# A change to a kernel

A Trainium2 kernel in Tile for eight cores. Each change is traced through the code before it is run; then its result is given, and at the end why.

## The inputs

From the reference program:

~~~python
kernel_name = 'mk_xattn_seq_d1_seqx_r4_dbc7b7'
~~~

The reference program's inputs, by name, type and shape, before any split over the cores:

~~~text
x: bfloat16 [16, 128, 320]
ctx_2048: bfloat16 [16, 128, 512]
L0_xattn_to_q_w: bfloat16 [320, 320]
L0_xattn_to_k_w: bfloat16 [512, 320]
L0_xattn_to_v_w: bfloat16 [512, 320]
L0_xattn_to_k_object_w: bfloat16 [512, 320]
L0_xattn_to_v_object_w: bfloat16 [512, 320]
L0_xattn_to_k_others_w: bfloat16 [512, 320]
L0_xattn_to_v_others_w: bfloat16 [512, 320]
L0_xattn_to_k_ip_w: bfloat16 [512, 320]
L0_xattn_to_v_ip_w: bfloat16 [512, 320]
L0_xattn_to_out_w: bfloat16 [320, 320]
L0_xattn_to_out_b: bfloat16 [320]
~~~

## The kernel

This version passes the check below.

~~~python
import concourse.bass as bass
from concourse import mybir
from concourse.libnrt import (
    PhysicalAddress,
    get_dma_mask_from_physical,
    logical_to_physical_core_id,
)
BF = mybir.dt.bfloat16
F32 = mybir.dt.float32
I32 = mybir.dt.int32
U32 = mybir.dt.uint32
AF = mybir.ActivationFunctionType
ALU = mybir.AluOpType
AX = mybir.AxisListType
ET = mybir.EngineType
ALL = [list(range(8))]
MESH = ("core_a", "core_b", "hbm")
SAFE = -1.0
LO = [0, 77, 120, 124, 128]
SMALL = ["L0_xattn_to_k_object_w", "L0_xattn_to_k_others_w",
         "L0_xattn_to_v_object_w", "L0_xattn_to_v_others_w"]
def _tiles():
    out = []
    for g in (0, 1):
        out.append([[(j, 2 * g + ii, e, 8 * j + 2 * (2 * g + ii) + e, 4 * j + 2 * ii + e)
                     for j in (0, 1) for e in (0, 1)] for ii in (0, 1)])
    out.append([[(2, 2 + ii, e, 16 + 2 * ii + e, 2 * ii + e) for e in (0, 1)] for ii in (0, 1)])
    return out
TILES = _tiles()
def input_shard_spec():
    spec = {"x": (MESH, None, None)}
    for n in SMALL:
        spec[n] = (None, MESH)
    return spec
def kernel(tc, ins, outs):
    nc = tc.nc
    out = outs[0]
    x, ctx = ins["x"], ins["ctx_2048"]
    W = {k: ins["L0_xattn_" + k] for k in
         ("to_q_w", "to_k_w", "to_v_w", "to_k_ip_w", "to_v_ip_w", "to_out_w", "to_out_b")}
    with tc.manual_schedule(), \
            tc.tile_pool(name="c", bufs=1) as cp, tc.tile_pool(name="w", bufs=4) as wp, \
            tc.tile_pool(name="zs", bufs=4, space=bass.MemoryType.PSUM) as zs, \
            tc.tile_pool(name="zo", bufs=2, space=bass.MemoryType.PSUM) as zo, \
            tc.tile_pool(name="zm", bufs=2, space=bass.MemoryType.PSUM) as zm:
        T = lambda name, shape, dt=BF: cp.tile([128] + shape, dt, name=name)
        S = lambda shape, dt=F32: zs.tile([128] + shape, dt, tag="s", name="s")
        O = lambda shape, dt=F32: zo.tile([128] + shape, dt, tag="o", name="o")
        M = lambda shape, dt=F32: zm.tile([128] + shape, dt, tag="m", name="m")
        ctxs = T("ctxs", [512])
        nc.scalar.dma_start(out=ctxs[:], in_=ctx[:, 77:85, :])
        wsm = T("wsm", [4, 4, 40])
        for m, n in enumerate(SMALL):
            [nc.sync, nc.scalar][m % 2].dma_start(out=wsm[:, m], in_=ins[n].rearrange("(p j) d -> p j d", j=4))
        pid = nc.sync.partition_id()
        ct = T("ct", [2, 512])
        nc.sync.dma_start(out=ct[:], in_=ctx[bass.ds(pid * 2, 2), :, :].rearrange("b t c -> t b c"))
        xs = T("xs", [2, 320])
        nc.scalar.dma_start(out=xs[:], in_=x.rearrange("b t c -> t b c"))
        wq = cp.tile([80, 4, 320], BF, name="wq")
        nc.scalar.dma_start(out=wq[:], in_=W["to_q_w"].rearrange("(p j) d -> p j d", j=4))
        wkt, wki, wvt, wvi = [T(n, [4, 320]) for n in ("to_k_w", "to_k_ip_w", "to_v_w", "to_v_ip_w")]
        def loadw(t, name):
            nc.sync.dma_start(out=t[:], in_=W[name].rearrange("(p j) d -> p j d", j=4))
        loadw(wkt, "to_k_w")
        loadw(wki, "to_k_ip_w")
        warm = T("warm", [1], F32)
        nc.gpsimd.memset(warm[:], 0.0)
        pmf = T("pmf", [128], I32)
        nc.gpsimd.iota(pmf[:], [[-1, 128]], base=0, channel_multiplier=1)
        nc.scalar.activation(warm[:], warm[:], AF.Exp)
        wz = T("wz", [512])
        nc.vector.memset(wz[:].bitcast(U32), 0)
        wps = M([512])
        def spin(n, cols=512):
            for _ in range(n):
                nc.tensor.matmul(wps[:, 0:cols], wz[:, 0:128], wz[:, 0:cols], start=True, stop=True)
        kvs = T("kvs", [2, 2, 320])
        nc.vector.memset(kvs[:].rearrange("p a b c -> p (a b c)").bitcast(U32), 0)
        ident = T("ident", [128])
        nc.vector.tensor_scalar(ident[:], pmf[:], 0, None, op0=ALU.is_equal)
        pidx = pmf[:, 0:1]
        pb = T("pb", [2], I32)
        nc.vector.tensor_scalar(pb[:, 0:1], pidx, 4, None, op0=ALU.bitwise_and)
        nc.vector.tensor_scalar(pb[:, 1:2], pidx, 16, None, op0=ALU.bitwise_and)
        msk = T("msk", [4], F32)
        nc.vector.tensor_scalar(msk[:, 0:1], pb[:, 0:1], 0, None, op0=ALU.is_equal)
        nc.vector.tensor_scalar(msk[:, 1:2], pb[:, 0:1], 4, None, op0=ALU.is_equal)
        nc.vector.tensor_scalar(msk[:, 2:3], pb[:, 1:2], 0, None, op0=ALU.is_equal)
        nc.vector.tensor_scalar(msk[:, 3:4], pb[:, 1:2], 16, None, op0=ALU.is_equal)
        cti = T("cti", [4, 2, 128])
        nc.vector.memset(cti[:].rearrange("p a b c -> p (a b c)").bitcast(U32), 0)
        vb = T("vb", [2, 20, 4, 16])
        nc.vector.memset(vb[:].rearrange("p a b c d -> p (a b c d)").bitcast(U32), 0)
        on = T("on", [2, 3, 4, 128])
        nc.gpsimd.memset(on[:, :, 2, :, 64:128], 0.0)
        ot = T("ot", [2, 3, 128])
        nc.gpsimd.memset(ot[64:128, :, 2], 1.0)
        gat = T("gat", [8, 2, 320])
        ctsT = T("ctsT", [4, 128])
        ctT = T("ctT", [4, 2, 77])
        xt = cp.tile([80, 4, 2, 128], BF, name="xt")
        fidx = T("fidx", [128], I32)
        nc.gpsimd.iota(fidx[:], [[1, 128]], base=0, channel_multiplier=0)
        ones = T("ones", [128])
        nc.gpsimd.memset(ones[:], 1.0)
        si = T("si", [6], I32)
        nc.gpsimd.iota(si[:], [[-4, 6]], base=128, channel_multiplier=1)
        negT = T("negT", [2, 128])
        nc.gpsimd.memset(negT[:], 0.0)
        spin(5)
        tp = O([4, 128], BF)
        for j in range(4):
            nc.tensor.transpose(tp[:, j], ctxs[:, j::4], ident[:])
        nc.vector.tensor_copy(ctsT[:], tp[:])
        ge = T("ge", [5], F32)
        for s, lo in enumerate(LO):
            nc.vector.tensor_scalar(ge[:, s:s + 1], pidx, lo, None, op0=ALU.is_ge)
        seg = T("seg", [4], F32)
        nc.vector.tensor_tensor(seg[:], ge[:, 0:4], ge[:, 1:5], op=ALU.subtract)
        segb = T("segb", [4])
        nc.vector.tensor_copy(segb[:], seg[:])
        hp = T("hp", [129], I32)
        nc.vector.tensor_scalar(hp[:, 0:128], fidx[:], 4, None, op0=ALU.logical_shift_right)
        nc.vector.tensor_scalar(hp[:, 128:129], pidx, 4, None, op0=ALU.logical_shift_right)
        hpf = T("hpf", [1], F32)
        nc.vector.tensor_copy(hpf[:], hp[:, 128:129])
        blk = T("blk", [128])
        nc.vector.tensor_scalar(blk[:], hp[:, 0:128], hpf[:], None, op0=ALU.is_equal)
        spin(2)
        sp = O([4, 40])
        for j in range(4):
            nc.tensor.matmul(sp[:], ctsT[:, j], wsm[:, :, j], start=j == 0, stop=j == 3)
        stmp = T("stmp", [2, 40], F32)
        ssb = T("ssb", [2, 40])
        nc.vector.tensor_scalar(stmp[:], sp[:, 0::2], msk[:, 0:1], None, op0=ALU.mult)
        nc.vector.scalar_tensor_tensor(ssb[:], sp[:, 1::2], msk[:, 1:2], stmp[:],
                                       op0=ALU.mult, op1=ALU.add)
        with tc.collective(replica_groups=ALL, shared_outs=[kvs[:]], sems=1) as cc:
            tot = 0
            for w in (0, 1):
                tot += cc.remote_dma_broadcast_einops(
                    kvs[120:128, w].rearrange("q b (R d) -> q b R d", R=8), ssb[:, w],
                    remote_sem=cc.sems[0], rearrange="R (S b q) d -> S q b R d",
                    sizes={"b": 2, "q": 8})
            cc.wait_inc(cc.sems[0], tot, acquire=[kvs[:]])
        nc.vector.tensor_copy(wvt[:, 0, 0:1], ssb[:, 0, 0:1])
        loadw(wvt, "to_v_w")
        loadw(wvi, "to_v_ip_w")
        wo = T("wo", [3, 320])
        for j in (0, 1):
            nc.sync.dma_start(out=wo[64 * j:64 * j + 64, 0:2],
                              in_=W["to_out_w"][128 * j:128 * j + 128].rearrange("(g r) c -> r g c", g=2))
        nc.sync.dma_start(out=wo[0:64, 2], in_=W["to_out_w"][256:320])
        nc.sync.dma_start(out=wo[64:65, 2], in_=W["to_out_b"][:].unsqueeze(0))
        for b in (0, 1):
            xp = S([4, 128], BF)
            for j in range(4):
                nc.tensor.transpose(xp[0:80, j], xs[:, b, j::4], ident[:])
            nc.scalar.copy(xt[:, :, b], xp[0:80])
        spin(1)
        for b in (0, 1):
            tp = S([4, 128], BF)
            for j in range(4):
                nc.tensor.transpose(tp[:, j], ct[:, b, j::4], ident[:])
            nc.vector.tensor_copy(ctT[:, :, b], tp[:, :, 0:77])
            nc.scalar.copy(cti[:, :, b, 77:120], tp[:, :, 85:128])
        qT = T("qT", [3, 2, 128])
        amax = T("amax", [6], F32)
        kT = T("kT", [3, 2, 128])
        ke = [[T("ke%d%d" % (j, e), [2, 128]) for e in (0, 1)] for j in range(3)]
        for j in range(3):
            lo = min(128 * j, 192)
            qp = [O, O, M][j]([2, 128])
            for c in range(4):
                nc.tensor.matmul(qp[:], wq[:, c, lo:lo + 128], xt[:, c], start=c == 0, stop=c == 3)
            nc.scalar.copy(qT[:, j], qp[:])
            nc.vector.tensor_reduce(amax[:, j:j + 1], qT[:, j], axis=AX.XY, op=ALU.max, apply_absolute_value=True)
        sm = T("sm", [6], I32)
        nc.vector.tensor_scalar(sm[:], si[:], 31, None, op0=ALU.bitwise_and)
        ind = T("ind", [6, 128])
        for s in range(4):
            nc.vector.tensor_scalar(ind[:, :, LO[s]:LO[s + 1]],
                                    sm[:].unsqueeze(2).broadcast_to([128, 6, LO[s + 1] - LO[s]]),
                                    s, None, op0=ALU.is_equal)
        kps = [S([2, 128]) for j in range(3)]
        for w, rhs, lo_, hi_ in ((wkt, ctT[:], 0, 77), (wki, cti[:, :, :, 77:120], 77, 120)):
            for j in range(3):
                lo = min(128 * j, 192)
                for c in range(4):
                    nc.tensor.matmul(kps[j][:, :, lo_:hi_], w[:, c, lo:lo + 128], rhs[:, c],
                                     start=c == 0, stop=c == 3)
        for j in range(3):
            lo = min(128 * j, 192)
            for b in (0, 1):
                nc.tensor.matmul(kps[j][:, b, 120:128], kvs[:, 0, b, lo:lo + 128], ident[:, 120:128],
                                 start=True, stop=True)
            nc.scalar.copy(kT[:, j], kps[j][:])
            if j < 2:
                for e in (0, 1):
                    nc.vector.tensor_scalar(ke[j][e][:], kT[:, j], msk[:, 2 + e:3 + e], None, op0=ALU.mult)
        def vproj(s, b, ring, evac):
            m = 77 if s == 0 else 128
            vp = ring([20, 16])
            for c in range(4):
                nc.tensor.matmul(vp[0:m], [ctT, cti][s][:, c, b, 0:m], [wvt, wvi][s][:, c],
                                 start=c == 0, stop=c == 3)
            evac(vb[0:m, b, :, s], vp[0:m])
        steps = [(b, g) for b in (0, 1) for g in range(3)]
        pt, st = {}, {}
        osb = T("osb", [2, 320])
        def scores(n, shift):
            b, g = steps[n]
            st[n] = [S([4, 128]) for ii in (0, 1)]
            for k in range(len(TILES[g][0])):
                for ii in (0, 1):
                    j, i, e, h, slot = TILES[g][ii][k]
                    r = slice(32 * i, 32 * i + 32)
                    nc.tensor.matmul(st[n][ii][:, k], ke[j][e][r, b], qT[r, j, b], start=True, stop=not shift)
                    if shift:
                        nc.tensor.matmul(st[n][ii][:, k], ind[r, 2 * j + e], negT[r, b], start=False, stop=True)
        def expo(n):
            m = len(TILES[steps[n][1]][0])
            if n not in pt:
                pt[n] = wp.tile([128, 2, 4, 128], BF, tag="pt", name="pt")
            for ii in (0, 1):
                nc.scalar.activation(pt[n][:, ii, 0:m], st[n][ii][:, 0:m], AF.Exp, scale=0.25)
        def maxima(b):
            negm = T("negm%d" % b, [4, 8, 4])
            nc.vector.memset(negm[:], 0.0)
            for banks in TILES:
                for heads in banks:
                    sq = S([4, 128])
                    for k, (j, i, e, h, slot) in enumerate(heads):
                        r = slice(32 * i, 32 * i + 32)
                        nc.tensor.matmul(sq[:, k], qT[r, j, b], ke[j][e][r, b], start=True, stop=True)
                    n, i, t = len(heads), heads[0][1], 2 * heads[0][0]
                    for s in range(4):
                        nc.vector.tensor_reduce(negm[:, i, t:t + n, s], sq[:, 0:n, LO[s]:LO[s + 1]],
                                                axis=AX.X, op=ALU.max, negate=True)
            tp = M([128], BF)
            nc.tensor.transpose(tp[:], negm[:].rearrange("p i s t -> p (i s t)"), ident[:])
            nc.vector.tensor_copy(negT[:, b], tp[:])
        def pv(n):
            b, g = steps[n]
            m = 2 * len(TILES[g][0])
            lt = M([8, 4])
            heads = [(ii, k) + TILES[g][ii][k][3:] for ii in (0, 1) for k in range(m // 2)]
            for ii, k, h, slot in heads:
                nc.tensor.matmul(lt[:, slot], pt[n][:, ii, k], segb[:], start=True, stop=True)
            rl = wp.tile([128, 8, 4], F32, tag="rl", name="rl")
            nc.vector.reciprocal(rl[:, 0:m], lt[:, 0:m])
            o = O([8, 4, 16])
            for ii, k, h, slot in heads:
                nc.tensor.matmul(o[:, slot], pt[n][:, ii, k], vb[:, b, h], start=True, stop=True)
            nc.vector.tensor_tensor(
                on[:, b, g, :, 0:16 * m].rearrange("p s (h d) -> p h s d", d=16), o[:, 0:m],
                rl[:, 0:m].unsqueeze(3).broadcast_to([128, m, 4, 16]), op=ALU.mult)
        def comb(n):
            b, g = steps[n]
            op = M([128])
            for s in range(4):
                nc.tensor.matmul(op[:], on[:, b, g, s], ident[:], start=s == 0, stop=s == 3)
            m = 128 if g < 2 else 64
            nc.scalar.copy(ot[0:m, b, g], op[0:m])
        fp = {}
        def proj(b, g):
            if g < 0:
                fp[b] = [S([160]) for c in (0, 1)]
            for c in (0, 1):
                cs = slice(160 * c, 160 * c + 160)
                if g < 0:
                    nc.tensor.matmul(fp[b][c][:], ident[:], xs[:, b, cs], start=True, stop=False)
                    continue
                m = 128 if g < 2 else 65
                nc.tensor.matmul(fp[b][c][:], ot[0:m, b, g], wo[0:m, g, cs], start=False, stop=g == 2)
                if g == 2:
                    [nc.vector.tensor_copy, nc.scalar.copy][c](osb[:, b, cs], fp[b][c][:])
        for b in (0, 1):
            for s in (2, 3):
                nc.gpsimd.tensor_scalar(vb[96:128, b, :, s],
                                        kvs[96:128, 1, b].rearrange("p (h d) -> p h d", d=16),
                                        seg[96:128, s:s + 1], None, op0=ALU.mult)
        vproj(0, 0, O, nc.scalar.copy)
        scores(0, False)
        expo(0)
        nc.vector.tensor_reduce(amax[:, 3:6], kT[:].rearrange("p j b k -> p j (b k)"), axis=AX.X, op=ALU.max,
                                apply_absolute_value=True)
        aprod = T("aprod", [3])
        nc.vector.tensor_tensor(aprod[:], amax[:, 0:3], amax[:, 3:6], op=ALU.mult)
        for e in (0, 1):
            nc.vector.tensor_scalar(ke[2][e][:], kT[:, 2], msk[:, 2 + e:3 + e], None, op0=ALU.mult)
        scores(1, False)
        expo(1)
        vproj(1, 0, O, nc.vector.tensor_copy)
        bnd = M([8])
        nc.tensor.matmul(bnd[:, 0:3], blk[:], aprod[:], start=True, stop=True)
        ok = T("ok", [3])
        nc.vector.tensor_scalar(ok[:], bnd[:, 0:3], 4.0 * SAFE, None, op0=ALU.is_le)
        vproj(0, 1, M, nc.vector.tensor_copy)
        cnt = M([1])
        for j in range(3):
            nc.tensor.matmul(cnt[:], ones[:], ok[:, j:j + 1], start=j == 0, stop=j == 2)
        cnti = T("cnti", [1], I32)
        nc.vector.tensor_copy(cnti[:], cnt[:])
        scores(2, False)
        expo(2)
        pv(0)
        safe = nc.values_load(cnti[0:1, 0:1], engines=(ET.PE, ET.Activation, ET.DVE), min_val=0, max_val=384)
        with tc.If(safe < 384, preferred_fallthrough_block=False):
            for b in (0, 1):
                maxima(b)
            for n in range(3):
                scores(n, True)
                expo(n)
            pv(0)
        scores(3, True)
        expo(3)
        pv(1)
        scores(4, True)
        vproj(1, 1, M, nc.vector.tensor_copy)
        comb(0)
        expo(4)
        pv(2)
        scores(5, True)
        comb(1)
        expo(5)
        pv(3)
        comb(2)
        pv(4)
        for g in range(-1, 3):
            proj(0, g)
        comb(3)
        pv(5)
        proj(1, -1)
        proj(1, 0)
        comb(4)
        proj(1, 1)
        comb(5)
        proj(1, 2)
        with tc.collective(replica_groups=ALL, shared_outs=[gat[:]], sems=4) as cc:
            for arm in tc.SwitchCoreId([ET.Pool], n=128):
                rank = arm.logical % 8
                phys = lambda r: logical_to_physical_core_id(arm.logical - rank + r, arm.node_id_4)
                dst = phys(0)
                pa_ = PhysicalAddress.from_phys(dst, node_id=arm.node_id_4)
                for b in (0, 1):
                    if rank:
                        cc.remote_dma(gat[:, rank, b], osb[:, b], remote_sem=cc.sems[2 * b + rank // 4],
                                      dma_engine_mask=get_dma_mask_from_physical(phys(rank), dst),
                                      pid=pa_.pnc, routing_id=pa_.rid)
                if rank == 0:
                    cc.wait_entry_barrier(synchronizes=[gat[:]])
                    for b in (0, 1):
                        for f, ranks in enumerate((range(1, 4), range(4, 8))):
                            n = sum(bin(get_dma_mask_from_physical(phys(r), dst)).count("1") for r in ranks)
                            cc.wait_inc(cc.sems[2 * b + f], n, acquire=[gat[:, ranks[0]:ranks[-1] + 1, b]])
        ov = out[:, :, :].rearrange("(r b) t c -> b t r c", b=2)
        with tc.If(pid == 0):
            for b in (0, 1):
                nc.sync.dma_start(out=ov[b][:, 0], in_=osb[:, b])
                for lo, hi in ((1, 4), (4, 8)):
                    nc.sync.dma_start(out=ov[b][:, lo:hi], in_=gat[:, lo:hi, b])
~~~

## The check

Each version is built for the chip and then run in the instruction-level simulator with its race detector on. The run must end, and the outputs must be finite and agree with the reference within bounds. A version can fail by a data race, a semaphore race, a deadlock, NaN or inf, wrong values, a read of memory that it has not written, or a refusal by the build. The simulator fills memory that was never written with NaN and refuses most reads of bytes that still belong to an earlier tile. Tile gives a tile its slot at its first write; tiles of one tag take their slots in the order in which the code first writes them, while other ready work may be reordered; a deadlock over slots is found when the kernel is built.

## Change 1, to the kernel above

~~~diff
--- before.py
+++ after.py
@@ -199,19 +199,24 @@
             if j < 2:
                 for e in (0, 1):
                     nc.vector.tensor_scalar(ke[j][e][:], kT[:, j], msk[:, 2 + e:3 + e], None, op0=ALU.mult)
+        vp = {}
         def vproj(s, b, ring, evac):
             m = 77 if s == 0 else 128
-            vp = ring([20, 16])
+            vp[s, b] = ring([20, 16])
             for c in range(4):
-                nc.tensor.matmul(vp[0:m], [ctT, cti][s][:, c, b, 0:m], [wvt, wvi][s][:, c],
+                nc.tensor.matmul(vp[s, b][0:m], [ctT, cti][s][:, c, b, 0:m], [wvt, wvi][s][:, c],
                                  start=c == 0, stop=c == 3)
-            evac(vb[0:m, b, :, s], vp[0:m])
+            if evac is not None:
+                vevac(s, b, evac)
+        def vevac(s, b, evac):
+            m = 77 if s == 0 else 128
+            evac(vb[0:m, b, :, s], vp[s, b][0:m])
         steps = [(b, g) for b in (0, 1) for g in range(3)]
         pt, st = {}, {}
         osb = T("osb", [2, 320])
-        def scores(n, shift):
+        def scores(n, shift, ring=S):
             b, g = steps[n]
-            st[n] = [S([4, 128]) for ii in (0, 1)]
+            st[n] = [ring([4, 128]) for ii in (0, 1)]
             for k in range(len(TILES[g][0])):
                 for ii in (0, 1):
                     j, i, e, h, slot = TILES[g][ii][k]
@@ -230,7 +235,7 @@
             nc.vector.memset(negm[:], 0.0)
             for banks in TILES:
                 for heads in banks:
-                    sq = S([4, 128])
+                    sq = M([4, 128])
                     for k, (j, i, e, h, slot) in enumerate(heads):
                         r = slice(32 * i, 32 * i + 32)
                         nc.tensor.matmul(sq[:, k], qT[r, j, b], ke[j][e][r, b], start=True, stop=True)
@@ -288,32 +293,33 @@
                                 apply_absolute_value=True)
         aprod = T("aprod", [3])
         nc.vector.tensor_tensor(aprod[:], amax[:, 0:3], amax[:, 3:6], op=ALU.mult)
-        for e in (0, 1):
-            nc.vector.tensor_scalar(ke[2][e][:], kT[:, 2], msk[:, 2 + e:3 + e], None, op0=ALU.mult)
         scores(1, False)
         expo(1)
-        vproj(1, 0, O, nc.vector.tensor_copy)
         bnd = M([8])
         nc.tensor.matmul(bnd[:, 0:3], blk[:], aprod[:], start=True, stop=True)
         ok = T("ok", [3])
         nc.vector.tensor_scalar(ok[:], bnd[:, 0:3], 4.0 * SAFE, None, op0=ALU.is_le)
-        vproj(0, 1, M, nc.vector.tensor_copy)
+        vproj(1, 0, O, None)
         cnt = M([1])
         for j in range(3):
             nc.tensor.matmul(cnt[:], ones[:], ok[:, j:j + 1], start=j == 0, stop=j == 2)
         cnti = T("cnti", [1], I32)
         nc.vector.tensor_copy(cnti[:], cnt[:])
-        scores(2, False)
-        expo(2)
-        pv(0)
+        for e in (0, 1):
+            nc.vector.tensor_scalar(ke[2][e][:], kT[:, 2], msk[:, 2 + e:3 + e], None, op0=ALU.mult)
+        vproj(0, 1, O, None)
         safe = nc.values_load(cnti[0:1, 0:1], engines=(ET.PE, ET.Activation, ET.DVE), min_val=0, max_val=384)
         with tc.If(safe < 384, preferred_fallthrough_block=False):
             for b in (0, 1):
                 maxima(b)
-            for n in range(3):
-                scores(n, True)
+            for n in (0, 1):
+                scores(n, True, M)
                 expo(n)
-            pv(0)
+        vevac(1, 0, nc.vector.tensor_copy)
+        scores(2, True)
+        expo(2)
+        pv(0)
+        vevac(0, 1, nc.vector.tensor_copy)
         scores(3, True)
         expo(3)
         pv(1)
~~~

### Trace

1. The diff, hunk by hunk.
- `vproj` keeps its PSUM tile in a dict `vp[s, b]`. The copy moves to `vevac`, which is skipped when `evac is None`. `scores` gains `ring=S`.
- `maxima` takes `sq` from tag "m" (2 slots) instead of "s" (4 slots).
- The two `ke[2][e]` writes move from before `scores(1, False)` to just before `values_load`. `vproj(1,0)` and `vproj(0,1)` both use ring O (2 slots) with no copy. The unshifted `scores(2)`, `expo(2)` and `pv(0)` go.
- Inside the If, the loop covers n = 0, 1 on ring M, and `pv(0)` leaves. After the If come `vevac(1,0)`, `scores(2, True)`, `expo(2)`, `pv(0)`, `vevac(0,1)`.

2. Is the If body taken? `ok` compares `bnd <= 4.0 * SAFE`, which is −4. `bnd` is a sum of products of absolute maxima, hence at least 0. So `ok` is 0, `cnt` is 0, and `safe < 384` holds. The body runs, and both `negT` halves are written in it.

3. O slots. First-write order in tag "o": `tp`(0), `sp`(1), `qp0`(0), `qp1`(1), `vp[0,0]`(0), `vp[1,0]`(1), `vp[0,1]`(0), then `o` of pv(0)(1) and `o` of pv(1)(1).
- `vp[0,0]` is read by `nc.scalar.copy` at once, so slot 0 frees for `vp[0,1]`.
- Both O slots are then held across the If. Does anything in the body ask for O? `maxima` uses only M, and `scores(n, True, M)` uses M; `pv(0)`, which does ask for O, is now outside. Nothing in the body needs an O slot.
- After the If, `vevac(1,0)` stands before `pv(0)` on the Vector engine and waits only on PE's four matmuls of `vproj(1,0)`. Slot 1 is free for pv(0)'s `o`.
- pv(1)'s `o` takes the O slot that frees first: slot 1 after pv(0)'s `tensor_tensor`, since slot 0 needs `vevac(0,1)`. That follows pv(0)'s `tensor_tensor` on the Vector engine, whose inputs are `o` and `rl` of pv(0), all issued on PE before `scores(3)` and pv(1). There is no cycle.

4. M slots. Before the If: `wps`, `qp2`, `bnd`, `cnt`. `wps` has its last write in `spin(1)`, well before `bnd`. `bnd` is read by `ok`, and `cnt` by `cnti`, before the If. Old `vproj(0,1, M)` no longer competes.
- In `maxima(0)`, six `sq` tiles rotate through two slots. Tile 0 is matmuls then four reductions; tile 2 waits for tile 0's reductions. The Vector engine waits for nothing from a later `sq`. The seventh tile, `tp`, takes a slot after sq 4, and `tensor_copy(negT[:, b], tp[:])` frees it. `maxima(1)` repeats this.
- `scores(0, True, M)` first writes both banks at k = 0 (ii = 0, then 1), so both slots must be free. They are freed by the last reductions and the negT copy. The shifted matmuls read negT anyway.
- `expo(0)` then frees the pair for `scores(1, True, M)`, and `expo(1)` frees it for pv(0)'s `lt`. The ring is tight but acyclic.

5. S slots. `kps` takes three, all read by `nc.scalar.copy(kT[:, j], kps[j][:])`. Then `scores(0, False)` takes two, `scores(1, False)` two and `scores(2, True)` two; the last pair reuses slots freed by `expo(0)` or earlier, on Activation before the If. `scores(3)` needs slots freed by `expo(1)`'s first call. The rebinding of `st[0]` and `st[1]` inside the If only changes Python names; their S readers have already been recorded.

6. Bank conflicts and accumulation on M. Do different row tiles meet in one bank? In `scores`, ii = 0 and ii = 1 have different `i`, hence different row tiles, but separate M tiles and so separate banks. Inside a bank all k share one i; `ind[r]` and `negT[r]` use the same r.
- The start/accumulate pair for each k is issued consecutively within its bank. The Trainium skill's PSUM page says a first matmul clears the written-bits of the whole bank; the pair of k = 0 is closed before k = 1 starts, so no partial sum is lost.
- In `sq`, each list `heads` has one i. A following `sq` or `st` in the same slot waits for the Vector or Activation read.

7. `ke[2]`: who reads it first? `scores(1)` has g = 1, with j in (0, 1) only. The first readers are `maxima` (third group, j = 2) and `scores(2, True)`. Both come after the moved writes `nc.vector.tensor_scalar(ke[2][e][:], ...)`. Written in time.

8. `vb`: pv(0) reads `vb[:, 0, h]`, all four segments. Segment 0 comes from `vproj(0,0)`, segment 1 from `vevac(1,0)`, segments 2 and 3 from gpsimd; the memset covers the rest. For b = 1, segment 0 is written by `vevac(0,1)` and segment 1 by `vproj(1,1)`, both before `pv(3)`. `vevac` reads `vp[0,1][0:77]`, exactly what the matmuls with m = 77 wrote. The key is `(s, b)` in both functions, so names match. `vproj(1,1, M, nc.vector.tensor_copy)` still copies at once.

9. `pt` and shift consistency. pt[0] and pt[1] are first written before the If and rewritten inside through the `n not in pt` test; no reader lies between, and both writes are on Activation. pt[2] is first written after the If, so first-write order stays 0, 1, 2, 3; pt[4] takes slot 0 after pv(0). `scores(2, True)` uses `ind[r, 4 + e]` and `negT[r, 0]`, both written. All heads of batch 0 are thus shifted before pv(0), pv(1) and pv(2), as before. If the body were skipped, negT would hold the zeros of its memset.

10. Ordering across the If. `vp[1,0]` and `vp[0,1]` are written by PE before it and read by Vector after it. These are ordinary tile accesses, for which Tile places the waits. The removed `pv(0)` calls wrote `rl` and `on`; the remaining one writes `on[:, 0, 0]` before `comb(0)`. Operands are legal: Vector reads one PSUM tensor per copy, and `[20, 16]` fp32 is 1280 bytes, within one bank.

11. Weighing. The riskiest access is pv(0)'s `o` on ring O while two undrained V tiles hold both slots; `vevac(1, 0, nc.vector.tensor_copy)` ahead of it closes that. Next is M inside the If, closed by the reductions and `expo`. No fault was found, so the version is forecast to pass; the remaining doubt is the holding of PSUM tiles across a conditional.

Verdict before the run: it passes the check (chance of passing: 87 in 100).

### Result

The version passed the check.

## Why change 1 passed

A near version deadlocked:

~~~text
concourse.bass_interp.DeadlockException: Deadlock detected!
Tile m_456 (needed by I-403, BassTileConditionalBlock from kernel.py::312) is waiting for a slot of tag 'm' (without tag= or offset=, a tile's tag is its name) of pool 'zm' (bufs=2); only 1 of that tag's slots is held (by m_386), but this control-flow block can't start until as many are free as its body uses.
If the tiles on a line above must be live at the same time, raise bufs= for their tag or give some of them another tag.
Core 0, ins I-554, InstTensorCopy from kernel.py::213 deadlocked waiting for instruction I-403, BassTileConditionalBlock from kernel.py::312 to start in instruction I-554
[cut]
~~~

From that version to this one:

~~~diff
--- before.py
+++ after.py
@@ -215,7 +215,7 @@
         pt, st = {}, {}
         osb = T("osb", [2, 320])
-        def scores(n, shift):
+        def scores(n, shift, ring=S):
             b, g = steps[n]
-            st[n] = [S([4, 128]) for ii in (0, 1)]
+            st[n] = [ring([4, 128]) for ii in (0, 1)]
             for k in range(len(TILES[g][0])):
                 for ii in (0, 1):
@@ -236,5 +236,5 @@
             for banks in TILES:
                 for heads in banks:
-                    sq = S([4, 128])
+                    sq = M([4, 128])
                     for k, (j, i, e, h, slot) in enumerate(heads):
                         r = slice(32 * i, 32 * i + 32)
@@ -308,5 +308,5 @@
         for e in (0, 1):
             nc.vector.tensor_scalar(ke[2][e][:], kT[:, 2], msk[:, 2 + e:3 + e], None, op0=ALU.mult)
-        vproj(0, 1, M, None)
+        vproj(0, 1, O, None)
         safe = nc.values_load(cnti[0:1, 0:1], engines=(ET.PE, ET.Activation, ET.DVE), min_val=0, max_val=384)
         with tc.If(safe < 384, preferred_fallthrough_block=False):
@@ -314,5 +314,5 @@
                 maxima(b)
             for n in (0, 1):
-                scores(n, True)
+                scores(n, True, M)
                 expo(n)
         vevac(1, 0, nc.vector.tensor_copy)
~~~

The change could most easily have broken on PSUM tiles held across the If. `vproj(1, 0, O, None)` and `vproj(0, 1, O, None)` leave both slots of tag "o" undrained. Their copies, `vevac(1, 0, ...)` and `vevac(0, 1, ...)`, are issued on the Vector engine after the If.

The deciding rule comes from the message: a control-flow block "can't start until as many are free as its body uses". The body here is `maxima`, `scores(n, True, M)` and `expo`, and it writes no O tile, because `pv(0)` now follows the If. The body does use both slots of tag "m". The last M tiles before it, `bnd` and `cnt`, are read by `ok` and `cnti`, which do not wait for the block, so both slots can fall free.

The near version had `vproj(0, 1, M, None)`. The held `m_386` is its tile, since every other M tile first written before the block also has its last access before it. The body still took M tiles (`tp = M([128])` in `maxima`, once per batch, so two), and only one slot was free. The block waited for `m_386` to be released. `I-554` is an InstTensorCopy from line 213, the `evac(...)` line of `vevac`, and it waited for the block. Counting one number for each tile and each instruction of the body after `I-403` gives 456 for the first `tp`, as the message has it, and 554 for `vevac(1, 0, ...)`, the first instruction after the block. The copy that releases `m_386`, `vevac(0, 1, ...)`, is written later on the same engine and also follows the block. `vproj(0, 1, O, None)` breaks that cycle. Tile finds it while building, so no program would reach a chip.

The trace in hindsight. The forecast was right. Step 3 decided it with "Nothing in the body needs an O slot", together with step 4's "Old `vproj(0,1, M)` no longer competes", which names the very tile the near version kept in M.

Two details of step 3 are false, and neither changes the verdict. `vevac(1,0)` does not wait only on the four matmuls: the message shows a copy of `vevac` waiting for the block to start. And `rl` is not issued on PE: `nc.vector.reciprocal` writes it, from the `lt` that PE writes. The other steps hold. Recounted: seven M tiles per `maxima` call (six `sq`, one `tp`), `ok` threshold −4, a `[20, 16]` fp32 tile of 1280 bytes.

Step 4 argued slot rotation inside the body and did not state that the block needs its slots free at entry; its facts meet that rule too. Step 10's general trust in Tile's waits across the If, and step 11's doubt about tiles held across a conditional, are settled by the pass.

To carry over. When a change leaves a PSUM tile undrained across a Tile `If`, count for each pool tag the slots that the body uses against those still held when the block must start, and check whether the held tile's release is issued after the block.
